# A change to a kernel

A Trainium2 kernel in raw Bass. Each change is traced through the code before it is run; then its result is given, and at the end why.

## The inputs

From the reference program:

~~~python
kernel_name = 'mk_adaln_d1_jaxref_r4_82917f'
_drawn_inputs = setup_inputs
def setup_inputs(seed: int=0):
    np.random.seed(seed)
    _w = jnp.asarray
    def _L0_attn_setup():
        import jax, jax.numpy as jnp
        import numpy as np
        B, S, DIN, DIM = (1, 1024, 256, 256)
        NH, NKV = (16, 4)
        HD = DIM // NH
        GS = NH // NKV
        key = jax.random.key(seed)
        ks = jax.random.split(key, 5)
        def w(k, shape, fan_in):
            return jax.random.normal(k, shape, jnp.float32) * fan_in ** (-0.5)
        return {'x': jax.random.normal(ks[0], (B, S, DIN), jnp.float32), 'wq': w(ks[1], (DIM, DIN), DIN), 'wk': w(ks[2], (NKV * HD, DIN), DIN), 'wv': w(ks[3], (NKV * HD, DIN), DIN), 'wo': w(ks[4], (DIM, DIM), DIM)}
    _L0_attn_in = _L0_attn_setup()
    def _L0_ffn_setup():
        import jax, jax.numpy as jnp
        import numpy as np
        HIDDEN = 256
        INTER = 1024
        key = jax.random.key(seed)
        k1, k2, k3, k4, k5 = jax.random.split(key, 5)
        hidden_states = jax.random.normal(k1, (4, 512, HIDDEN), dtype=jnp.float32)
        W1 = jax.random.normal(k2, (HIDDEN, INTER), dtype=jnp.float32) * (1.0 / np.sqrt(HIDDEN))
        b1 = jax.random.normal(k3, (INTER,), dtype=jnp.float32) * 0.02
        W2 = jax.random.normal(k4, (INTER, HIDDEN), dtype=jnp.float32) * (1.0 / np.sqrt(INTER))
        b2 = jax.random.normal(k5, (HIDDEN,), dtype=jnp.float32) * 0.02
        return {'hidden_states': hidden_states, 'W1': W1, 'b1': b1, 'W2': W2, 'b2': b2}
    _L0_ffn_in = _L0_ffn_setup()
    _L0_c = _w((lambda *s: np.random.randn(*s).astype(np.float32) * 0.05)(2, 256))
    _L0_wmod = _w((lambda *s: np.random.randn(*s).astype(np.float32) * 0.05)(256, 6 * 256) * 256 ** (-0.5))
    _d = {'L0_attn_x': _L0_attn_in['x'], 'L0_attn_wq': _L0_attn_in['wq'], 'L0_attn_wk': _L0_attn_in['wk'], 'L0_attn_wv': _L0_attn_in['wv'], 'L0_attn_wo': _L0_attn_in['wo'], 'L0_ffn_W1': _L0_ffn_in['W1'], 'L0_ffn_b1': _L0_ffn_in['b1'], 'L0_ffn_W2': _L0_ffn_in['W2'], 'L0_ffn_b2': _L0_ffn_in['b2'], 'L0_c': _L0_c, 'L0_wmod': _L0_wmod}
    _x0 = _d['L0_attn_x']
    _d['L0_attn_x'] = jax.random.normal(jax.random.fold_in(jax.random.key(seed), 1), (2, 2048, 256), dtype=_x0.dtype)
    del _x0
    return _d
def setup_inputs(seed=0):
    import zlib
    import numpy as np
    out = dict(_drawn_inputs(seed))
    spreads = {}
    factors = {'L0_ffn_b1': 8.0, 'L0_ffn_b2': 8.0}
    for name, (base, spread) in spreads.items():
        noise = np.random.default_rng([zlib.crc32(name.encode()), seed]).standard_normal(out[name].shape)
        drawn = base * np.exp(spread * noise) if base else spread * noise
        out[name] = jnp.asarray(drawn.astype(out[name].dtype))
    for name, factor in factors.items():
        out[name] = (out[name] * factor).astype(out[name].dtype)
    return out
~~~

## The kernel

This version passes the check below. Parts that the changes do not touch are left out, as marked.

~~~python
from contextlib import ExitStack
import numpy as np
import concourse.bass as bass
from concourse import mybir
F32 = mybir.dt.float32
F32R = mybir.dt.float32r
BF16 = mybir.dt.bfloat16
ACT = mybir.ActivationFunctionType
ALU = mybir.AluOpType
AX_X = mybir.AxisListType.X
B, S, D = 2, 2048, 256
HEADS, GROUPS, HD = 16, 4, 16
GH = HEADS // GROUPS
INTER = 1024
EPS = 1e-5
SCALE = float(HD) ** -0.5
P = 128
CHUNK = 512
CT = CHUNK // P
CHUNKS = S // CHUNK
TILES = S // P
DH = D // P
MT = INTER // P
HALF_HEADS = HEADS // DH
Q_PARTS = (0, 0, 0, 1, 1, 2)
K_PARTS = (0, 1, 2, 0, 1, 0)
ROWS = len(Q_PARTS) * HD
SHIFT_ROWS = ROWS + 2
VW = 32
RING = 3
BEGUN = 1
DMA = 16
NEG = -3.0e38
BANKS = 8
MISC = 7
SCORE_BANKS = (0, 1, 2)
MAX_BANKS = (3, 4, 5)
OUT_BANK = 6
SPLIT = ("q", "kv", "up")
PIECES = {"q": DH, "kv": DH, "wo": 2, "up": DH, "down": MT}
LEAD = 2.8
SCALES = 6
PROBS = 3
VALUES = 1.9
XN = 1
def columns(c, j):
    return CHUNK - max(0, j - CT * c) * P
def te_time(step):
    if step[0] == "scores":
        return columns(step[1], step[3])
    if step[0] == "values":
        return 4 * columns(step[1], step[3])
    if step[0] == "fill":
        return (3 if step[1] in SPLIT else 4) * CHUNK if step[1] in PIECES else 2 * CHUNK
    return 0
def ve_time(step):
    _, c, _, _, i, k = step
    return CHUNK + 64 if k < c else (i + 1) * P + 64
WINDOW = 16
HOP = 150
ROW_DMA = 2300
class Model:
    def __init__(self):
        self.pe = self.act = self.dve = self.pool = 0.0
        self.done = {}
        self.exps, self.frees, self.scored = [], [], {}
        self.bank = 0.0
    def get(self, *key):
        return self.done.get(key, float("inf"))
    def ready(self, step):
        kind = step[0]
# ... lines 72 to 102 left out
        if kind in ("xn1", "xn2"):
# ... lines 104 to 108 left out
        _, what, c, n, piece = step
        when = [self.bank + HOP if piece == 0 else 0]
        if what in ("xT", "hT"):
# ... lines 112 to 127 left out
    def on_act(self, width, ready):
        self.act = max(self.act, ready + HOP) + 52 + 0.83 * width
        return self.act
    def on_dve(self, width, ready):
        self.dve = max(self.dve, ready + HOP) + 65 + 1.04 * width
        return self.dve
    def take(self, step):
        kind, ready = step[0], self.ready(step)
# ... lines 136 to 163 left out
        elif kind in ("ln1", "ln2"):
# ... lines 165 to 167 left out
        elif kind in ("xn1", "xn2"):
# ... lines 169 to 207 left out
    for place, step in enumerate(plan):
# ... lines 209 to 213 left out
        _, _, q = min((max(model.ready(q[-1][1]), model.pe), q[-1][0], n) for n, q in enumerate(queues)
                      if q and q[-1][0] <= first + WINDOW)
# ... lines 216 to 218 left out
def make_plan():
    def fill(what, c, count):
        return [("fill", what, c, n, p) for n in range(count) for p in range(PIECES.get(what, 1))]
    def maxima(c, g):
        return [("max", c, g, m, i, k) for m in range(GH) for i in range(CT) for k in range(c + 1)]
    def project(c):
        steps = fill("kv", c, 1) + fill("q", c, 1) + [("middle", "kv", c, 0)]
        return steps + fill("q", c, DH)[DH:] + [("middle", "q", c, 0)] + fill("v", c, 1) + [("middle", "q", c, 1)]
    def stats(kind, c):
        return [(kind, c, i) for i in range(CT)]
# ... lines 229 to 233 left out
    def spread(steps, begin, end):
        for n, step in enumerate(steps):
            placed.append((begin + (n + 0.5) * (end - begin) / len(steps), len(placed), step))
# ... lines 237 to 293 left out
        middle.insert(spot, ("scale", n))
    middle = [("load", CHUNKS - 1), ("load_back",), ("shifts", 1)] + fit(middle)
    end = CHUNKS - 1
    maxima_0 = maxima(0, 0)
    loads = [("load", c) for c in range(CHUNKS - 1)]
    rows = [("negmax", 0, 0), ("maxrows", 0, 0)]
    intro = loads + stats("ln1", 0) + fill("mod", 0, 1) + [("shifts", 0)] + stats("xn1", 0) + fill("xT", 0, DH)
    intro += [("split", "qkv")] + project(0) + fill("gate", 0, B) + [("split", "up")] + maxima_0 + rows
    turn = {}
    for ahead_too in (True, False):
        def ahead(steps):
            return steps if ahead_too else []
        up, down = fill("up", end, MT), fill("down", end, CT // 2)
        steps = ahead(loads + stats("ln1", 0) + [("shifts", 0)]) + [("fill", "oT", *rounds[-1], 0)]
# ... lines 308 to 316 left out
def ends(step):
    return step[0] == "fill" and step[4] == PIECES.get(step[1], 1) - 1
class Tally:
    def __init__(self, sections, count, base=0, chosen=None):
        self.base, self.upto, total = base, [], []
        for sec, steps in enumerate(sections):
            upto, sum_ = {}, 0
            for step in steps:
                sum_ += count(step) if count else step in chosen[sec]
                upto[step] = sum_
            self.upto.append(upto)
            total.append(sum_)
        self.intro, self.body = total[0], total[1]
    def value(self, sec, b, k):
        if sec == INTRO:
            return self.base + k
        return b * self.body + (self.intro + self.base + k)
    def before(self, sec, b):
        return self.value(sec, b, 0)
    def at(self, sec, b, step, plus=0):
        return self.value(sec, b, self.upto[sec][step] + plus)
INTRO, BODY, LAST = range(3)
def banks(sections):
    found, ring = [], (MISC,) + SCORE_BANKS
    for steps in sections:
        units = [n for n, s in enumerate(steps) if s[0] == "values"]
        here, turn = {}, 0
        for n, step in enumerate(steps):
            if step[0] == "fill" and step[:4] not in here:
                beside = units and n < units[-1]
                here[step[:4]] = MISC if beside else ring[turn % len(ring)]
                turn += not beside
        found.append(here)
    return found
def adaln_block(nc, x, w_q, w_kv, w_o, w_up, b_up, w_down, b_down, cond, w_mod, out):
# ... lines 352 to 356 left out
    def steps(kind, *rest):
        return lambda s: s[:1 + len(rest)] == (kind, *rest)
    def tally(select, by=1, base=0):
        return Tally(sections, lambda s: by if select(s) else 0, base)
    def last_tile(s, *kinds):
        return s[0] in kinds and s[2] == CT - 1
    def splits(s):
        return ends(s) and s[1] in ("q", "kv")
    def column(s):
        return s[3] if s[1] == "q" else DH
    fills = tally(ends, base=BEGUN)
    drains = []
    for bank in range(BANKS):
# ... lines 370 to 380 left out
    lns = tally(lambda s: last_tile(s, "ln1", "ln2"), 3)
    norms = tally(lambda s: last_tile(s, "ln1", "ln2"))
    rstds = tally(lambda s: last_tile(s, "ln1", "ln2"), 2)
    xns = tally(lambda s: last_tile(s, "xn1", "xn2"))
# ... lines 385 to 391 left out
    shifted = [tally(steps("shifts", n)) for n in range(2)]
    with ExitStack() as ctx:
        def sb(name, shape, dt=F32):
            return ctx.enter_context(nc.sbuf_tensor(name, shape, dt))
        def sem(name):
            return ctx.enter_context(nc.semaphore(name))
        psum = ctx.enter_context(nc.psum_tensor("psum", [P, BANKS, CHUNK], F32))
        wq = [sb(f"wq{n}", [P, DH, D], F32R) for n in range(2)]
        wkv = [sb(f"wkv{n}", [P, DH, P], F32R) for n in range(2)]
        wup = [sb(f"wup{n}", [P, DH, INTER], F32R) for n in range(2)]
        bup = sb("bup", [P, MT])
# ... lines 403 to 405 left out
        cnd = sb("cnd", [P, DH, B])
# ... lines 407 to 410 left out
        mod = sb("mod", [P, 2, 2 * DH, B])
        shifts = sb("shifts", [P, 2, 2 * DH])
        gate = sb("gate", [P, B, 2 * D])
# ... lines 414 to 419 left out
        stats = sb("stats", [P, CT, 6])
# ... lines 421 to 439 left out
        probs = sb("probs", [P, PROBS, GH, CHUNK])
        o_sb = sb("o_sb", [P, CHUNK])
        inv_sum = sb("inv_sum", [P, CT, GH])
        ctx_tok = sb("ctx_tok", [P, CT, GROUPS, GH * HD])
        ctxT = sb("ctxT", [P, DH, CHUNK])
        relu = sb("relu", [P, MT, CHUNK])
        wmod = relu[:, 0:6, :].rearrange("p m n -> p (m n)").rearrange("p (k n) -> p k n", k=DH)
        gate_pos, gate_abs = relu[:, 6, :], relu[:, 7, :]
        wup_raw = probs[:, 0].rearrange("p h n -> p (h n)").rearrange("p (k n) -> p k n", k=DH)
        wq_raw = probs[:, 1, 0].rearrange("p (k n) -> p k n", k=DH)
        wkv_raw = probs[:, 1, 1, 0:DH * P].rearrange("p (k n) -> p k n", k=DH)
        s_cond = sem("cond_loaded")
        s_bup = sem("bup_loaded")
        s_wmod = sem("wmod_loaded")
        s_wq = sem("wq_loaded")
        s_wup = sem("wup_loaded")
        s_wback = sem("w_back_loaded")
        s_x = [sem(f"x_loaded{c}") for c in range(CHUNKS)]
        s_stack = [sem(f"stack_loaded{n}") for n in range(DH + 1)]
        s_negrow = sem("neg_rows_in_stack")
        s_out = [sem(f"out_stored{c}") for c in range(CHUNKS)]
        s_fill = sem("fill_ready")
# ... lines 462 to 476 left out
        s_mod = sem("mod_ready")
        s_shifts = [sem(f"shifts{n}_ready") for n in range(2)]
        s_gate = sem("gate_steps")
# ... lines 480 to 486 left out
        s_w_hi = sem("weight_high_part_ready")
        s_w = sem("weight_parts_ready")
# ... lines 489 to 495 left out
        def unit_columns(c, j):
            return max(0, j - CT * c) * P
        def slices(m, n=P):
            return slice(m * n, (m + 1) * n)
        def fill_end(what, c, n):
            return ("fill", what, c, n, PIECES.get(what, 1) - 1)
        def shape_oT(bank):
            return psum[:, bank, :].rearrange("p (i m v) -> p i m v", i=CT, m=GH)
        def batch_of(sec, b, step):
            ahead = step[0] == "shifts" and step[1] == 0 or step[0] == "ln1" and step[1] == 0 \
                or step[0] == "load" and step[1] < CHUNKS - 1
            return b + 1 if sec == BODY and ahead else b
        def ring_wait(eng, semaphore, tally, sec, b, n):
            eng.wait_ge(semaphore, tally.value(sec, b, max(n + 1, RING)))
        def wait_drained(eng, sec, b, what, c, n):
            bank = bank_in[sec][("fill", what, c, n)]
            eng.wait_ge(s_drained[bank], drains[bank].at(sec, b, fill_end(what, c, n)))
        def wait_filled(eng, sec, b, step):
            eng.wait_ge(s_fill, fills.at(sec, b, step))
        def wait_apart(eng, semaphore, value):
            eng.wait_ge(semaphore, value)
            eng.sem_inc(s_apart, 1)
        def split_weights(which):
            return [(wkv, wkv_raw), (wq, wq_raw)] if which == "qkv" else [(wup, wup_raw)]
        block = ctx.enter_context(nc.Block())
        @block.sync
        def _(sp):
            for s in s_out + s_stack + [s_negrow]:
                sp.sem_inc(s, DMA)
            for s in s_drained + [s_fill, s_o]:
                sp.sem_inc(s, BEGUN)
            def emit(sec, b):
                for step in sections[sec]:
                    kind = step[0]
                    if kind == "load_back":
                        sp.wait_ge(s_fill, fills.before(sec, b))
                        sp.dma_start(wo_g[:], w_o.rearrange("(k p) n -> p k n", p=P)).then_inc(s_wback, DMA)
                        sp.dma_start(bdown_g[:], b_down.partition_broadcast(P)).then_inc(s_wback, DMA)
                        sp.dma_start(wdown_g[:], w_down.rearrange("(k p) n -> p k n", p=P)).then_inc(s_wback, DMA)
                    elif kind == "load":
                        c, of = step[1], batch_of(sec, b, step)
                        sp.wait_ge(s_out[c], 2 * DMA * of + DMA)
                        sp.dma_start(xs[:, c], x[bass.ds(of, 1), slices(c, CHUNK), :]
                                     .rearrange("a (t p) d -> p (a t) d", p=P)).then_inc(s_x[c], DMA)
                    elif splits(step) or kind == "middle":
                        what, c = step[1:3]
                        n = column(step)
                        parts = Q_PARTS if n < DH else K_PARTS
                        ready = ((0, s_hi),) if splits(step) else ((1, s_mid), (2, s_lo))
                        for p, written in ready:
                            sp.wait_ge(written, projections.at(sec, b, fill_end(*step[1:4])))
                            for r in (r for r, q in enumerate(parts) if q == p):
                                if n < DH:
                                    sp.dma_start(q_stack[slices(r, HD), c % 2, slices(n, HALF_HEADS), :],
                                                 part[p][:, n, :]).then_inc(s_stack[n], DMA)
                                else:
                                    sp.dma_start(k_stack[slices(r, HD), :, slices(c, CHUNK)],
                                                 part[p][P // 2:P, n, :]).then_inc(s_stack[n], DMA)
                    elif kind == "maxrows":
                        _, c, g = step
                        sp.wait_ge(s_max_free, frees.at(sec, b, step))
                        sp.dma_start(q_stack[ROWS:SHIFT_ROWS, c % 2, slices(g, GH), :],
                                     neg_rows[:]).then_inc(s_negrow, DMA)
                    elif ends(step) and step[1] == "down":
                        _, _, c, n, _ = step
                        wait_drained(sp, sec, b, "down", c, n)
                        sp.dma_start(out[bass.ds(b, 1), slices(2 * c + n, CHUNK // 2), :]
                                     .rearrange("a (t p) d -> p (a t) d", p=P),
                                     xs[:, c, slices(n, 2), :]).then_inc(s_out[c], DMA)
            emit(INTRO, 0)
            with sp.Fori(0, B - 1) as b:
                emit(BODY, b)
            emit(LAST, B - 1)
            for c in range(CHUNKS):
                sp.wait_ge(s_out[c], 2 * DMA * B + DMA)
        @block.gpsimd
        def _(pool):
# ... lines 573 to 584 left out
            nc.gpsimd.memset(values[:], 1.0).then_inc(s_const, 1)
            pool.wait_ge(s_const, 7)
            pool.wait_ge(s_cexp, 1)
            nc.gpsimd.tensor_scalar(cnd_r[:], cnd_e[:], 1.0, None, ALU.add).then_inc(s_csteps, 1)
            pool.wait_ge(s_csteps, 1)
            nc.gpsimd.tensor_tensor(cnd_e[:], cnd_r[:], mone[:], ALU.pow).then_inc(s_csteps, 1)
            pool.wait_ge(s_csteps, 2)
            nc.gpsimd.tensor_tensor(silu[:], cnd[:], cnd_e[:], ALU.mult).then_inc(s_silu, 1)
            pool.wait_ge(s_silu, 1)
            nc.gpsimd.tensor_copy(silu_rep[:], silu[:].unsqueeze(3).to_broadcast([P, DH, B, P])).then_inc(s_rep, 1)
            def emit(sec, b):
                for step in sections[sec]:
                    kind = step[0]
                    if last_tile(step, "ln1", "ln2"):
                        pool.wait_ge(s_var, norms.at(sec, b, step))
                        nc.gpsimd.tensor_tensor(rstd[:], var_eps[:], mhalf[:], ALU.pow).then_inc(s_rstd, 1)
                        pool.wait_ge(s_rstd, rstds.at(sec, b, step, -1))
                        nc.gpsimd.tensor_tensor(shift[:], neg_mean[:], rstd[:], ALU.mult).then_inc(s_rstd, 1)
                    elif last_tile(step, "xn2"):
                        c = step[1]
                        pool.wait_ge(s_xn, xns.at(sec, b, step))
                        if c == 0:
                            pool.wait_ge(s_scaled, scaled.at(sec, b, ("scale", 1)))
                        nc.gpsimd.tensor_tensor(xs[:, c], xs[:, c],
                                                bdown_g[:].unsqueeze(1).to_broadcast([P, CT, D]),
                                                ALU.add).then_inc(s_bias, 1)
                    elif kind == "scale":
                        n = step[1]
                        if n == 0:
                            pool.wait_ge(s_gate, 5 * B)
                            wait_apart(pool, s_wback, 3 * DMA * b + 3 * DMA)
                        ga, gb = (gate[:, bass.ds(b, 1), slices(k, D)] for k in range(2))
                        if n == 0:
                            nc.gpsimd.tensor_tensor(wo_g[:], wo_g[:], ga.to_broadcast([P, DH, D]),
                                                    ALU.mult).then_inc(s_scaled, 1)
                        elif n == 1:
                            nc.gpsimd.tensor_tensor(bdown_g[:].unsqueeze(1), bdown_g[:].unsqueeze(1), gb,
                                                    ALU.mult).then_inc(s_scaled, 1)
                        else:
                            k = slices(n - 2, MT // (SCALES - 2))
                            nc.gpsimd.tensor_tensor(wdown_g[:, k, :], wdown_g[:, k, :],
                                                    gb.to_broadcast([P, MT // (SCALES - 2), D]),
                                                    ALU.mult).then_inc(s_scaled, 1)
                    elif kind == "middle":
                        n = column(step)
                        pool.wait_ge(s_mid, projections.at(sec, b, fill_end(*step[1:])))
                        nc.gpsimd.tensor_tensor(part[2][:, n, :], rest[:, n, :], part[1][:, n, :],
                                                ALU.subtract).then_inc(s_lo, 1)
                    elif kind == "scores" and step[1:4] in diagonal and step[4] % 2:
                        _, c, g, j, h = step
                        u, first = unit_no[(c, g, j)], unit_columns(c, j)
                        wait_apart(pool, s_exp, exps.at(sec, b, step))
                        p = probs[:, u % PROBS, h - 1:h + 1, first:first + P]
                        nc.gpsimd.affine_select(out=p, in_=p, compare_op=ALU.is_ge, fill=0.0, base=0,
                                                pattern=[[0, 2], [1, P]],
                                                channel_multiplier=-1).then_inc(s_masked, 1)
            emit(INTRO, 0)
            with pool.Fori(0, B - 1) as b:
                emit(BODY, b)
            emit(LAST, B - 1)
        @block.scalar
        def _(act):
            for k in range(DH):
                act.dma_start(cnd[:, k, :], cond[slices(k), :]).then_inc(s_cond, DMA)
            for w, src, done in ((wmod, w_mod, s_wmod), (wq_raw, w_q, s_wq), (wkv_raw, w_kv, s_wq), (wup_raw, w_up, s_wup)):
                act.dma_start(w, src.rearrange("(k p) n -> p k n", p=P)).then_inc(done, DMA)
            act.dma_start(bup[:], b_up).then_inc(s_bup, DMA)
            act.sem_inc(s_exp, RING)
            act.wait_ge(s_cond, DH * DMA)
            nc.scalar.activation(cnd_e[:], cnd[:], ACT.Exp, scale=-1.0).then_inc(s_cexp, 1)
            def split_high(sec, b, step, n):
                act.wait_ge(s_stack[n], stacks[n].at(sec, b, step, -DMA * len(Q_PARTS)))
                wait_filled(act, sec, b, step)
                bank = bank_in[sec][step[:4]]
                nc.scalar.activation(part[0][:, n, :], psum[:, bank, :], ACT.Copy).then_inc(s_hi, 1)
            def emit(sec, b):
                for step in sections[sec]:
                    kind = step[0]
                    if kind == "scores":
                        _, c, g, j, h = step
                        u, first = unit_no[(c, g, j)], unit_columns(c, j)
                        n = u * GH + h
                        act.wait_ge(s_scores, scores.at(sec, b, step))
                        nc.scalar.activation(probs[:, u % PROBS, h, first:], psum[:, SCORE_BANKS[n % RING], first:],
                                             ACT.Exp, scale=SCALE).then_inc(s_exp, 1)
                    elif kind in ("xn1", "xn2"):
                        _, c, i = step
                        if i == 0:
                            act.wait_ge(s_rstd, rstds.at(sec, b, ("ln" + kind[2], c, CT - 1)))
                            act.wait_ge(s_fill, fills.at(sec, b, step))
                        last = nc.scalar.activation(xn[:, i, :], xs[:, c, i, :], ACT.Identity,
                                                    scale=rstd[:, i:i + 1], bias=shift[:, i:i + 1])
                        if i == CT - 1:
                            last.then_inc(s_xn, 1)
                    elif kind == "values" and step[3] == CT * (step[1] + 1) - 1:
                        act.wait_ge(s_pv, rounds.at(sec, b, step))
                        nc.scalar.activation(o_sb[:], psum[:, OUT_BANK, :], ACT.Copy).then_inc(s_o, 1)
                    elif kind == "split":
                        if step[1] == "qkv":
                            act.wait_ge(s_wq, 2 * DMA)
                        else:
                            act.wait_ge(s_wup, DMA)
                            act.wait_ge(s_bup, DMA)
                        for parts, raw in split_weights(step[1]):
                            nc.scalar.activation(parts[0][:], raw, ACT.Copy).then_inc(s_w_hi, 1)
                    elif kind == "middle":
                        wait_drained(act, sec, b, *step[1:])
                        n = column(step)
                        nc.scalar.activation(part[1][:, n, :], rest[:, n, :], ACT.Copy).then_inc(s_mid, 1)
                    if not ends(step):
                        continue
                    _, what, c, n, _ = step
                    bank = bank_in[sec][step[:4]]
                    src, done = psum[:, bank, :], s_drained[bank]
                    if what in ("xT", "hT"):
                        norm = ("xT", "hT").index(what)
                        if c == 0:
                            act.wait_ge(s_shifts[norm], shifted[norm].at(sec, b, ("shifts", norm)))
                        wait_filled(act, sec, b, step)
                        nc.scalar.activation(hT[:, n, :], src, ACT.Identity, scale=shifts[:, norm, DH + n:DH + n + 1],
                                             bias=shifts[:, norm, n:n + 1]).then_inc(done, 1)
                        wait_drained(act, sec, b, what, c, n)
                        nc.scalar.activation(h_parts[0][:, n, :], hT[:, n, :], ACT.Copy).then_inc(s_h_hi, 1)
                    elif what == "q":
                        split_high(sec, b, step, n)
                    elif what == "kv":
                        wait_filled(act, sec, b, step)
                        nc.scalar.activation(vT[:], psum[0:P // 2, bank, :], ACT.Copy).then_inc(s_vT, 1)
                        split_high(sec, b, step, DH)
                    elif what == "ctxT":
                        wait_filled(act, sec, b, step)
                        nc.scalar.activation(ctxT[:, n, :], src, ACT.Copy).then_inc(done, 1)
                    elif what == "up":
                        wait_filled(act, sec, b, step)
                        nc.scalar.activation(relu[:, n, :], src, ACT.Relu, bias=bup[:, n:n + 1]).then_inc(done, 1)
            emit(INTRO, 0)
            with act.Fori(0, B - 1) as b:
                emit(BODY, b)
            emit(LAST, B - 1)
        @block.vector
        def _(dve):
            dve.sem_inc(s_max_free, RING)
            pair_of_ones = float(np.array([0x3F803F80], np.uint32).view(np.float32)[0])
            nc.vector.memset(k_stack[ROWS:SHIFT_ROWS, :, :].bitcast(F32), pair_of_ones).then_inc(s_const, 1)
            def emit(sec, b):
                for step in sections[sec]:
                    kind = step[0]
                    if kind == "max":
# ... lines 733 to 736 left out
                        if k < c:
                            dve.wait_ge(s_max_ready, maxes.at(sec, b, step))
                            nc.vector.tensor_reduce(to, psum[:, bank, :], AX_X, ALU.max).then_inc(s_max_free, 1)
                        else:
                            wide = (i + 1) * P
                            wait_apart(dve, s_max_ready, maxes.at(sec, b, step))
                            nc.vector.tensor_tensor_reduce(scratch[:, n % RING, 0:wide], psum[:, bank, 0:wide],
                                                           causal[:, CHUNK - wide:], 1.0, NEG, ALU.add, ALU.max,
                                                           to).then_inc(s_max_free, 1)
                    elif kind == "negmax":
                        _, c, g = step
# ... lines 748 to 750 left out
                        dve.wait_ge(s_neg, negs.at(sec, b, step, -2))
                        nc.vector.tensor_copy(neg_parts[:, 0], neg_max[:]).then_inc(s_neg, 1)
                        dve.wait_ge(s_neg, negs.at(sec, b, step, -1))
                        nc.vector.tensor_tensor(neg_parts[:, 1], neg_max[:], neg_parts[:, 0],
                                                ALU.subtract).then_inc(s_neg, 1)
                    elif kind == "maxrows":
                        _, c, g = step
                        n = maxes.upto[sec][step] - 1
                        dve.wait_ge(s_negrow, negrows.at(sec, b, step, -DMA))
                        dve.wait_ge(s_max_ready, maxes.at(sec, b, step))
                        nc.vector.tensor_copy(neg_rows[:], psum[:].bitcast(BF16)[0:2 * GH * CT, MAX_BANKS[n % RING], 0:P])\
                            .then_inc(s_max_free, 1)
                    elif kind in ("ln1", "ln2"):
                        _, c, i = step
                        if kind == "ln1":
                            dve.wait_ge(s_x[c], DMA * batch_of(sec, b, step) + DMA)
                        else:
                            wait_drained(dve, sec, b, "wo", c, i // 2)
                        last = nc.vector.bn_stats(stats[:, i, :], xs[:, c, i, :])
                        if i == CT - 1:
                            last.then_inc(s_ln, 1)
                            wait_apart(dve, s_ln, lns.at(sec, b, step, -2))
                            for t in range(CT):
                                last = nc.vector.bn_aggr(mv[:, t, :], stats[:, t, :])
                            last.then_inc(s_ln, 1)
                            dve.wait_ge(s_ln, lns.at(sec, b, step, -1))
                            nc.vector.tensor_scalar(neg_mean[:], mv[:, :, 0], -1.0, None, ALU.mult).then_inc(s_ln, 1)
                            nc.vector.tensor_scalar(var_eps[:], mv[:, :, 1], EPS, None, ALU.add).then_inc(s_var, 1)
                    elif kind == "split":
                        for n, (parts, raw) in enumerate(split_weights(step[1])):
                            dve.wait_ge(s_w_hi, n + 1 if step[1] == "qkv" else 3)
                            nc.vector.tensor_tensor(parts[1][:], raw, parts[0][:].bitcast(F32),
                                                    ALU.subtract).then_inc(s_w, 1)
                    elif kind == "shifts":
                        norm = step[1]
                        if sec == INTRO:
                            dve.wait_ge(s_mod, 2)
                        elif norm == 0:
                            wait_drained(dve, sec, b, "xT", CHUNKS - 1, DH - 1)
                        else:
                            bank = bank_in[BODY][("fill", "hT", CHUNKS - 1, DH - 1)]
# ... lines 792 to 797 left out
                        continue
                    _, what, c, n, _ = step
                    bank = bank_in[sec][step[:4]]
                    done = s_drained[bank]
                    if what == "mod":
                        wait_filled(dve, sec, b, step)
                        of = psum[:, bank, 0:4 * DH * B].rearrange("p (a s e) -> p a s e", a=2, s=2)
                        to = mod[:].rearrange("p a (s h) e -> p a s (h e)", s=2)
                        nc.vector.tensor_copy(to[:, :, 0, :], of[:, :, 0, :]).then_inc(s_mod, 1)
                        nc.vector.tensor_scalar(to[:, :, 1, :], of[:, :, 1, :], 1.0, None, ALU.add).then_inc(s_mod, 1)
                        dve.wait_ge(s_mod, 2)
                        dve.sem_inc(done, 1)
                    elif what == "gate":
                        wait_filled(dve, sec, b, step)
                        if n > 0:
                            dve.wait_ge(s_gate, 5 * n)
                        nc.vector.tensor_scalar(gate_pos, psum[:, bank, :], 0.0, 2.0, ALU.is_ge,
                                                ALU.mult).then_inc(s_gate, 1)
                        nc.vector.tensor_copy(gate[:, n], psum[:, bank, :]).then_inc(s_gate, 1)
                        dve.wait_ge(s_gate, 5 * n + 2)
                        dve.sem_inc(done, 1)
                        nc.vector.scalar_tensor_tensor(gate_abs, gate[:, n], -1.0, gate[:, n], ALU.mult,
                                                       ALU.max).then_inc(s_gate, 1)
                        dve.wait_ge(s_gate, 5 * n + 3)
                        nc.vector.tensor_scalar(gate_abs, gate_abs, 0.25, None, ALU.max).then_inc(s_gate, 1)
                        dve.wait_ge(s_gate, 5 * n + 4)
                        nc.vector.scalar_tensor_tensor(gate[:, n], gate_pos, -1.0, gate_abs, ALU.add,
                                                       ALU.mult).then_inc(s_gate, 1)
                    elif splits(step):
                        n = column(step)
                        dve.wait_ge(s_hi, projections.at(sec, b, step))
                        nc.vector.tensor_tensor(rest[:, n, :], psum[:, bank, :], part[0][:, n, :],
                                                ALU.subtract).then_inc(done, 1)
                    elif what == "v":
                        wait_filled(dve, sec, b, step)
# ... lines 833 to 835 left out
                    elif what == "oT":
                        o = shape_oT(bank)
                        wait_filled(dve, sec, b, step)
                        nc.vector.reciprocal(inv_sum[:], o[:, :, :, HD]).then_inc(s_inv, 1)
                        dve.wait_ge(s_inv, oTs.at(sec, b, step))
                        nc.vector.tensor_tensor(ctx_tok[:, :, n, :].rearrange("p i (m d) -> p i m d", m=GH),
                                                o[:, :, :, 0:HD],
                                                inv_sum[:].unsqueeze(3).to_broadcast([P, CT, GH, HD]),
                                                ALU.mult).then_inc(done, 1)
                    elif what in ("xT", "hT"):
                        dve.wait_ge(s_h_hi, hs.at(sec, b, step))
                        nc.vector.tensor_tensor(h_parts[1][:, n, :], hT[:, n, :], h_parts[0][:, n, :].bitcast(F32),
                                                ALU.subtract).then_inc(s_h, 1)
                    elif what in ("wo", "down"):
                        if what == "down":
# ... lines 851 to 853 left out
                        nc.vector.tensor_tensor(to, psum[:, bank, :].rearrange("p (t d) -> p t d", t=2), to,
                                                ALU.add).then_inc(done, 1)
            emit(INTRO, 0)
            with dve.Fori(0, B - 1) as b:
                emit(BODY, b)
            emit(LAST, B - 1)
        @block.tensor
        def _(pe):
            pe.wait_ge(s_const, 7)
            pe.wait_ge(s_wmod, DMA)
            def split_product(to, w, h, start, stop):
                nc.tensor.matmul(to, w[0], h[0], start=start, stop=False)
                nc.tensor.matmul(to, w[1], h[0], start=False, stop=False)
                return nc.tensor.matmul(to, w[0], h[1], start=False, stop=stop)
            def emit(sec, b):
                for step in sections[sec]:
# ... lines 870 to 903 left out
                    elif kind == "max":
# ... lines 905 to 907 left out
                        if (m, i, k) == (0, 0, 0) and g in (0, GROUPS // DH):
                            half = g // (GROUPS // DH)
                            for what, n_, col in (("q", half, half), ("kv", 0, DH)):
                                pe.wait_ge(s_stack[col], stacks[col].before(sec, b) if c == 0 and g
                                           else stacks[col].at(sec, b, fill_end(what, c, n_)))
                        ring_wait(pe, s_max_free, maxes, sec, b, n)
# ... lines 914 to 928 left out
                    bank = bank_in[sec][step[:4]]
                    to = psum[:, bank, :]
                    if piece == 0:
                        pe.wait_ge(s_drained[bank], drains[bank].at(sec, b, fill_end(what, c, n), -1))
                    if what == "mod":
                        pe.wait_ge(s_silu, 1)
                        for col, (which, half) in enumerate((w, h) for w in (0, 1, 3, 4) for h in range(DH)):
                            for k in range(DH):
                                last = nc.tensor.matmul(to[:, slices(col, B)], wmod[:, k, slices(which * DH + half)],
                                                        silu[:, k, :], start=(k == 0), stop=(k == DH - 1))
                    elif what == "gate":
                        pe.wait_ge(s_rep, 1)
                        for col, which in enumerate((2, 5)):
# ... lines 942 to 945 left out
                    elif what in ("xT", "hT"):
                        pe.wait_ge(s_xn, xns.at(sec, b, ("xn1" if what == "xT" else "xn2", c, CT - 1)))
                        for i in range(CT):
                            last = nc.tensor.transpose(to[:, slices(i)], xn[:, i, slices(n)], ident[:])
                    elif what in ("q", "kv"):
                        if what == "kv":
                            pe.wait_ge(s_h, hs.at(sec, b, fill_end("xT", c, piece)))
                        if what == "kv" and sec == INTRO:
                            pe.wait_ge(s_w, 2)
                        w = [w[:, piece, slices(n)] for w in (wq if what == "q" else wkv)]
                        last = split_product(to, w, [h[:, piece, :] for h in h_parts], piece == 0, piece == DH - 1)
# ... lines 957 to 1000 left out
def kernel(L0_attn_x, L0_attn_wq, L0_attn_wk, L0_attn_wv, L0_attn_wo, L0_ffn_W1, L0_ffn_b1, L0_ffn_W2, L0_ffn_b2,
# ... lines 1002 to 1004 left out
    def by_channel(w, heads):
        return w.reshape(heads, HD, D).transpose(1, 0, 2).reshape(heads * HD, D)
    wq = np.asarray(L0_attn_wq).reshape(DH, HALF_HEADS * HD, D)
    w_q = np.concatenate([by_channel(w, HALF_HEADS) for w in wq], 0).T
    w_kv = np.concatenate([np.asarray(L0_attn_wv), by_channel(np.asarray(L0_attn_wk), GROUPS)], 0).T
# ... lines 1010 to 1017 left out
    args = [nc.dram_tensor(name, a.shape, mybir.dt.from_np(a.dtype), kind="ExternalInput").ap()
            for name, a in arrays.items()]
    out = nc.dram_tensor("out", (B, S, D), F32, kind="ExternalOutput").ap()
# ... lines 1021 to 1024 left out
~~~

## The check

Each version is built for the chip and then run in the instruction-level simulator with its race detector on. The run must end, and the outputs must be finite and agree with the reference within bounds. A version can fail by a data race, a semaphore race, a deadlock, NaN or inf, wrong values, a read of memory that it has not written, or a refusal by the build. The simulator fills memory that was never written with NaN and refuses most reads of bytes that still belong to an earlier tile.

## Change 1, to the kernel above

~~~diff
--- before.py
+++ after.py
@@ -297,8 +297,9 @@
     maxima_0 = maxima(0, 0)
     loads = [("load", c) for c in range(CHUNKS - 1)]
     rows = [("negmax", 0, 0), ("maxrows", 0, 0)]
-    intro = loads + stats("ln1", 0) + fill("mod", 0, 1) + [("shifts", 0)] + stats("xn1", 0) + fill("xT", 0, DH)
-    intro += [("split", "qkv")] + project(0) + fill("gate", 0, B) + [("split", "up")] + maxima_0 + rows
+    intro = loads[:1] + stats("ln1", 0) + [("split", "qkv")] + fill("mod", 0, 1) + [("shifts", 0)] + stats("xn1", 0)
+    intro += fill("xT", 0, DH) + loads[1:] + project(0) + fill("mod", 0, 2)[1:] + fill("gate", 0, B)
+    intro += [("gates",), ("split", "up")] + maxima_0 + rows
     turn = {}
     for ahead_too in (True, False):
         def ahead(steps):
@@ -336,6 +337,7 @@
     def at(self, sec, b, step, plus=0):
         return self.value(sec, b, self.upto[sec][step] + plus)
 INTRO, BODY, LAST = range(3)
+GATE_STEPS = 6
 def banks(sections):
     found, ring = [], (MISC,) + SCORE_BANKS
     for steps in sections:
@@ -444,15 +446,13 @@
         ctxT = sb("ctxT", [P, DH, CHUNK])
         relu = sb("relu", [P, MT, CHUNK])
         wmod = relu[:, 0:6, :].rearrange("p m n -> p (m n)").rearrange("p (k n) -> p k n", k=DH)
-        gate_pos, gate_abs = relu[:, 6, :], relu[:, 7, :]
+        gate_sign, gate_abs = relu[:, 0:B, :], relu[:, B:2 * B, :]
         wup_raw = probs[:, 0].rearrange("p h n -> p (h n)").rearrange("p (k n) -> p k n", k=DH)
         wq_raw = probs[:, 1, 0].rearrange("p (k n) -> p k n", k=DH)
         wkv_raw = probs[:, 1, 1, 0:DH * P].rearrange("p (k n) -> p k n", k=DH)
         s_cond = sem("cond_loaded")
-        s_bup = sem("bup_loaded")
-        s_wmod = sem("wmod_loaded")
-        s_wq = sem("wq_loaded")
-        s_wup = sem("wup_loaded")
+        s_wmod = [sem(f"wmod_loaded{n}") for n in range(2)]
+        s_raw = {which: sem(f"w_{which}_loaded") for which in ("qkv", "up")}
         s_wback = sem("w_back_loaded")
         s_x = [sem(f"x_loaded{c}") for c in range(CHUNKS)]
         s_stack = [sem(f"stack_loaded{n}") for n in range(DH + 1)]
@@ -516,7 +516,7 @@
             eng.wait_ge(semaphore, value)
             eng.sem_inc(s_apart, 1)
         def split_weights(which):
-            return [(wkv, wkv_raw), (wq, wq_raw)] if which == "qkv" else [(wup, wup_raw)]
+            return [(wkv, wkv_raw, w_kv), (wq, wq_raw, w_q)] if which == "qkv" else [(wup, wup_raw, w_up)]
         block = ctx.enter_context(nc.Block())
         @block.sync
         def _(sp):
@@ -537,6 +537,11 @@
                         sp.wait_ge(s_out[c], 2 * DMA * of + DMA)
                         sp.dma_start(xs[:, c], x[bass.ds(of, 1), slices(c, CHUNK), :]
                                      .rearrange("a (t p) d -> p (a t) d", p=P)).then_inc(s_x[c], DMA)
+                    elif kind == "split":
+                        for _, raw, src in split_weights(step[1]):
+                            sp.dma_start(raw, src.rearrange("(k p) n -> p k n", p=P)).then_inc(s_raw[step[1]], DMA)
+                        if step[1] == "up":
+                            sp.dma_start(bup[:], b_up).then_inc(s_raw["up"], DMA)
                     elif splits(step) or kind == "middle":
                         what, c = step[1:3]
                         n = column(step)
@@ -611,7 +616,7 @@
                     elif kind == "scale":
                         n = step[1]
                         if n == 0:
-                            pool.wait_ge(s_gate, 5 * B)
+                            pool.wait_ge(s_gate, GATE_STEPS)
                             wait_apart(pool, s_wback, 3 * DMA * b + 3 * DMA)
                         ga, gb = (gate[:, bass.ds(b, 1), slices(k, D)] for k in range(2))
                         if n == 0:
@@ -625,6 +630,21 @@
                             nc.gpsimd.tensor_tensor(wdown_g[:, k, :], wdown_g[:, k, :],
                                                     gb.to_broadcast([P, MT // (SCALES - 2), D]),
                                                     ALU.mult).then_inc(s_scaled, 1)
+                    elif kind == "gates":
+                        for n in range(B):
+                            wait_drained(pool, sec, b, "gate", 0, n)
+                        nc.gpsimd.tensor_scalar(gate_sign, gate[:], 0.0, 2.0, ALU.is_ge, ALU.mult).then_inc(s_gate, 1)
+                        nc.gpsimd.tensor_scalar(gate_abs, gate[:], -1.0, None, ALU.mult).then_inc(s_gate, 1)
+                        pool.wait_ge(s_gate, 2)
+                        nc.gpsimd.tensor_scalar(gate_sign, gate_sign, -1.0, None, ALU.add).then_inc(s_gate, 1)
+                        nc.gpsimd.tensor_tensor(gate_abs, gate_abs, gate[:], ALU.max).then_inc(s_gate, 1)
+                        pool.wait_ge(s_gate, 4)
+                        nc.gpsimd.tensor_scalar(gate_abs, gate_abs, 0.25, None, ALU.max).then_inc(s_gate, 1)
+                        pool.wait_ge(s_gate, 5)
+                        nc.gpsimd.tensor_tensor(gate[:], gate_sign, gate_abs, ALU.mult).then_inc(s_gate, 1)
+                    elif step == ("split", "up"):
+                        pool.wait_ge(s_w_hi, 3)
+                        nc.gpsimd.tensor_tensor(wup[1][:], wup_raw, wup[0][:].bitcast(F32), ALU.subtract).then_inc(s_w, 1)
                     elif kind == "middle":
                         n = column(step)
                         pool.wait_ge(s_mid, projections.at(sec, b, fill_end(*step[1:])))
@@ -644,13 +664,12 @@
             emit(LAST, B - 1)
         @block.scalar
         def _(act):
-            for k in range(DH):
-                act.dma_start(cnd[:, k, :], cond[slices(k), :]).then_inc(s_cond, DMA)
-            for w, src, done in ((wmod, w_mod, s_wmod), (wq_raw, w_q, s_wq), (wkv_raw, w_kv, s_wq), (wup_raw, w_up, s_wup)):
-                act.dma_start(w, src.rearrange("(k p) n -> p k n", p=P)).then_inc(done, DMA)
-            act.dma_start(bup[:], b_up).then_inc(s_bup, DMA)
+            act.dma_start(cnd[:], cond.rearrange("(k p) b -> p k b", p=P)).then_inc(s_cond, DMA)
+            for n, columns_ in enumerate((slice(0, 2 * D), slice(2 * D, 6 * D))):
+                act.dma_start(wmod[:, :, columns_], w_mod.rearrange("(k p) n -> p k n", p=P)[:, :, columns_])\
+                    .then_inc(s_wmod[n], DMA)
             act.sem_inc(s_exp, RING)
-            act.wait_ge(s_cond, DH * DMA)
+            act.wait_ge(s_cond, DMA)
             nc.scalar.activation(cnd_e[:], cnd[:], ACT.Exp, scale=-1.0).then_inc(s_cexp, 1)
             def split_high(sec, b, step, n):
                 act.wait_ge(s_stack[n], stacks[n].at(sec, b, step, -DMA * len(Q_PARTS)))
@@ -680,12 +699,8 @@
                         act.wait_ge(s_pv, rounds.at(sec, b, step))
                         nc.scalar.activation(o_sb[:], psum[:, OUT_BANK, :], ACT.Copy).then_inc(s_o, 1)
                     elif kind == "split":
-                        if step[1] == "qkv":
-                            act.wait_ge(s_wq, 2 * DMA)
-                        else:
-                            act.wait_ge(s_wup, DMA)
-                            act.wait_ge(s_bup, DMA)
-                        for parts, raw in split_weights(step[1]):
+                        act.wait_ge(s_raw[step[1]], 2 * DMA)
+                        for parts, raw, _ in split_weights(step[1]):
                             nc.scalar.activation(parts[0][:], raw, ACT.Copy).then_inc(s_w_hi, 1)
                     elif kind == "middle":
                         wait_drained(act, sec, b, *step[1:])
@@ -714,6 +729,9 @@
                     elif what == "ctxT":
                         wait_filled(act, sec, b, step)
                         nc.scalar.activation(ctxT[:, n, :], src, ACT.Copy).then_inc(done, 1)
+                    elif what == "gate":
+                        wait_filled(act, sec, b, step)
+                        nc.scalar.activation(gate[:, n], src, ACT.Copy).then_inc(done, 1)
                     elif what == "up":
                         wait_filled(act, sec, b, step)
                         nc.scalar.activation(relu[:, n, :], src, ACT.Relu, bias=bup[:, n:n + 1]).then_inc(done, 1)
@@ -776,9 +794,9 @@
                             dve.wait_ge(s_ln, lns.at(sec, b, step, -1))
                             nc.vector.tensor_scalar(neg_mean[:], mv[:, :, 0], -1.0, None, ALU.mult).then_inc(s_ln, 1)
                             nc.vector.tensor_scalar(var_eps[:], mv[:, :, 1], EPS, None, ALU.add).then_inc(s_var, 1)
-                    elif kind == "split":
-                        for n, (parts, raw) in enumerate(split_weights(step[1])):
-                            dve.wait_ge(s_w_hi, n + 1 if step[1] == "qkv" else 3)
+                    elif step == ("split", "qkv"):
+                        for n, (parts, raw, _) in enumerate(split_weights("qkv")):
+                            dve.wait_ge(s_w_hi, n + 1)
                             nc.vector.tensor_tensor(parts[1][:], raw, parts[0][:].bitcast(F32),
                                                     ALU.subtract).then_inc(s_w, 1)
                     elif kind == "shifts":
@@ -801,28 +819,11 @@
                     done = s_drained[bank]
                     if what == "mod":
                         wait_filled(dve, sec, b, step)
-                        of = psum[:, bank, 0:4 * DH * B].rearrange("p (a s e) -> p a s e", a=2, s=2)
-                        to = mod[:].rearrange("p a (s h) e -> p a s (h e)", s=2)
-                        nc.vector.tensor_copy(to[:, :, 0, :], of[:, :, 0, :]).then_inc(s_mod, 1)
-                        nc.vector.tensor_scalar(to[:, :, 1, :], of[:, :, 1, :], 1.0, None, ALU.add).then_inc(s_mod, 1)
-                        dve.wait_ge(s_mod, 2)
+                        of = psum[:, bank, 0:2 * DH * B].rearrange("p (s h e) -> p s h e", s=2, h=DH)
+                        nc.vector.tensor_copy(mod[:, n, 0:DH], of[:, 0]).then_inc(s_mod, 1)
+                        nc.vector.tensor_scalar(mod[:, n, DH:], of[:, 1], 1.0, None, ALU.add).then_inc(s_mod, 1)
+                        dve.wait_ge(s_mod, 2 * n + 2)
                         dve.sem_inc(done, 1)
-                    elif what == "gate":
-                        wait_filled(dve, sec, b, step)
-                        if n > 0:
-                            dve.wait_ge(s_gate, 5 * n)
-                        nc.vector.tensor_scalar(gate_pos, psum[:, bank, :], 0.0, 2.0, ALU.is_ge,
-                                                ALU.mult).then_inc(s_gate, 1)
-                        nc.vector.tensor_copy(gate[:, n], psum[:, bank, :]).then_inc(s_gate, 1)
-                        dve.wait_ge(s_gate, 5 * n + 2)
-                        dve.sem_inc(done, 1)
-                        nc.vector.scalar_tensor_tensor(gate_abs, gate[:, n], -1.0, gate[:, n], ALU.mult,
-                                                       ALU.max).then_inc(s_gate, 1)
-                        dve.wait_ge(s_gate, 5 * n + 3)
-                        nc.vector.tensor_scalar(gate_abs, gate_abs, 0.25, None, ALU.max).then_inc(s_gate, 1)
-                        dve.wait_ge(s_gate, 5 * n + 4)
-                        nc.vector.scalar_tensor_tensor(gate[:, n], gate_pos, -1.0, gate_abs, ALU.add,
-                                                       ALU.mult).then_inc(s_gate, 1)
                     elif splits(step):
                         n = column(step)
                         dve.wait_ge(s_hi, projections.at(sec, b, step))
@@ -860,7 +861,6 @@
         @block.tensor
         def _(pe):
             pe.wait_ge(s_const, 7)
-            pe.wait_ge(s_wmod, DMA)
             def split_product(to, w, h, start, stop):
                 nc.tensor.matmul(to, w[0], h[0], start=start, stop=False)
                 nc.tensor.matmul(to, w[1], h[0], start=False, stop=False)
@@ -932,7 +932,8 @@
                         pe.wait_ge(s_drained[bank], drains[bank].at(sec, b, fill_end(what, c, n), -1))
                     if what == "mod":
                         pe.wait_ge(s_silu, 1)
-                        for col, (which, half) in enumerate((w, h) for w in (0, 1, 3, 4) for h in range(DH)):
+                        pe.wait_ge(s_wmod[n], DMA)
+                        for col, (which, half) in enumerate((3 * n + w, h) for w in range(2) for h in range(DH)):
                             for k in range(DH):
                                 last = nc.tensor.matmul(to[:, slices(col, B)], wmod[:, k, slices(which * DH + half)],
                                                         silu[:, k, :], start=(k == 0), stop=(k == DH - 1))
~~~

### Trace

1. Hunks in the diff's order:
   - intro: one `load` first, `("split","qkv")` before `mod`, a second `mod` fill, new `("gates",)`.
   - `GATE_STEPS = 6`.
   - aliases: `gate_sign` = relu[0:2], `gate_abs` = relu[2:4]. Semaphores: `s_wmod[2]` and `s_raw` replace `s_wmod`, `s_wq`, `s_wup`, `s_bup`.
   - `split_weights` returns the DRAM source as well.
   - sync queue: raw weights and `bup` are loaded at `split`.
   - gpsimd: `scale` waits for `GATE_STEPS`; new `gates` block; the low part of `("split","up")`.
   - scalar: `cnd` in one DMA, `wmod` in two, new split waits, a copy that drains each `gate` fill.
   - vector: only `("split","qkv")`; `mod` per n; the gate block removed.
   - tensor: the wait on `s_wmod` moves into `mod`.

2. Intro banks. The ring is (7,0,1,2), and no fill is beside values in the intro. The order is mod0 7, xT0 0, xT1 1, kv 2, q0 7, q1 0, v 1, mod1 2, gate0 7, gate1 0. Piece 0 of each waits on `s_drained[bank]`. The lines that build `drains` are left out, so other increments in those tallies are not visible. Each intro fill shown still has one drain.

3. `mod`. Does n=1 read the right columns? `3 * n + w` gives which 0,1 and then 3,4. Which 0,1 span columns 0..511, the first DMA; 3,4 span 768..1279, the second. `s_wmod[n]` is waited at 16 each. Four columns of B=2 give 8 values, and `2 * DH * B` = 8. `of` has shape [P,2,2,2], and `of[:,0]` fits `mod[:, n, 0:DH]`. `s_mod` reaches 2, then 4; `shifts` 0 needs 2 and reads the n=0 half. The vector queue passes the wait for 4 before the body's `shifts` 1. Gate matmuls read which 2 and 5, both in the second DMA, and the tensor queue has waited for it at mod1. This holds.

4. Raw loads. `s_raw["qkv"]` takes wkv and wq, 2*16 = 32; `s_raw["up"]` takes wup and bup, also 32. The scalar queue waits for `2 * DMA`, the full sum in both cases, so partial counts cannot mislead. The `cnd` DMA is one transfer and is awaited at 16. `bup` is later read by the scalar engine, after its own wait. Closed.

5. Can the new intro order deadlock? Sync issues load 0, then the qkv raw loads, with no wait on later work. The scalar split needs only those; the vector split needs `s_w_hi` 1 and 2; kv needs `s_w` 2. The gpsimd `middle` steps precede `gates`, which needs the scalar drains of gate0 and gate1. The scalar queue reaches these before its `split up`. No cycle appears in the printed lines.

6. `gates` arithmetic. Increments 1 and 2 write the sign times 2 and -gate; the wait for 2 precedes their reuse. Increments 3 and 4 write sign-1 and max(-gate, gate). The wait for 4, the clamp (5), the wait for 5, then the product (6). The total of 6 equals `GATE_STEPS`. Each gpsimd core works on its own partitions and the waits are present anyway. All operands are in SBUF; the PSUM read moved to the scalar engine, and GpSimd has no path to PSUM (the Trainium skill's PSUM page).

7. `gate_sign` and `gate_abs` lie on `wmod`, relu[0:6]. Are they written while matmuls still read? `wait_drained(pool, ..., "gate", 0, n)` for n=0 and 1 follows the scalar copy, which follows the fill of the last gate matmul. Matmuls complete in program order on the tensor engine, so mod0 and mod1 are finished too. The later relu writes by `up` sit behind `wo`, whose weights `scale` multiplies only after `s_gate` 6; the tensor-side wait on `s_scaled` is in lines left out, but the vector-side data chain is unchanged by this diff.

8. `s_w` now has two incrementers. Can the gpsimd increment satisfy the kv wait for 2? The gpsimd subtract follows `gates`, which follows gate fills, which follow kv on the tensor queue, already past `s_w` 2. Ordered, so no mixed count.

9. The moved subtract reads `wup_raw`, which is `probs[:, 0]`, all 4*512 = 2048 floats per partition, which is 2*1024. Who writes those bytes next? The scalar engine at unit 0: `probs[:, u % PROBS, h, first:]` with u=0, c=0, h=0, first=0, hence `probs[:,0,0,0:512]`. Its only printed wait is `act.wait_ge(s_scores, ...)`.

10. What ordered this before the change? The vector queue did the subtract at `("split","up")`, ahead of `maxima_0`, `negmax` and `maxrows`. VectorE is a strict FIFO (the Trainium skill's PSUM page), and a later vector instruction starts after the pipeline drains. The first scores use `q_stack` rows fed by `neg_rows`, written by the vector engine at `maxrows` and carried by sync. So the exp of unit 0 was downstream of the vector read through the data itself.

11. What orders it now? After `("split","up")` the intro has only `maxima_0` and `rows`. Gpsimd takes no part in `max`, `negmax` or `maxrows` in the printed branches. The subtract's only signal is `s_w` 3. Its natural waiter is the tensor queue's `up`, whose lines are left out; `up` of a chunk comes after that chunk's attention, hence after unit 0. The scalar engine's own `split up` read precedes its exp in its queue, but says nothing about the gpsimd read that begins after it. Gpsimd's `affine_select` on slot 0 follows in its queue, yet it waits for the exp rather than holding it back, and `scale` also comes later.

12. Could a left-out line close it? The tensor `scores` branch is left out. Unchanged code there would have needed no `s_w` wait, since the vector chain of step 10 sufficed. A wait on drains of bank 0 reaches the scalar copy of gate1, not the gpsimd subtract. Nothing printed closes it.

13. Is the overlap real in time? Gpsimd first runs six operations on 1024 elements, then a two-input one on 2048; the Trainium skill measures about 4.5 µs for that size and the chain before it adds several µs. The other side is 16 reductions of at most 512, a few copies and a row DMA of roughly 2 µs. The two spans are comparable, so the exp can overwrite `wup_raw` before it is read.

14. Ranking. Counts, shapes and the deadlock question close on printed lines; the aliases on relu rest in part on lines left out. The remaining fault is the unordered pair: the gpsimd read of `probs[:,0]` against the scalar exp writing it. The race detector should report this; corrupted low weight parts would only be its consequence. The residual doubt is an unseen wait in the tensor `scores` lines. The forecast is a data race.

Verdict before the run: it fails with a data race (chance of passing: 14 in 100).

### Result

The version was refused by the build.

~~~text
AssertionError: tensor_tensor on nc.gpsimd: max with in0 dt.float32, in1 dt.float32 and out dt.float32 has no Pool-engine datapath: with a floating-point out the Pool engine runs only pow, or add, subtract and mult on floating-point inputs (neuron-cc: NCC_IBIR766 "the Pool engine only supports pow/add/subtract/mult for float TensorTensor", or NCC_IXCG966 / NCC_IXCG083 when in0 is a 32- or 64-bit integer); use nc.vector.tensor_tensor
  line 1022, in kernel: adaln_block(nc, *args, out)
  line 576, in adaln_block: @block.gpsimd
  line 661, in _: emit(INTRO, 0)
  line 640, in emit: nc.gpsimd.tensor_tensor(gate_abs, gate_abs, gate[:], ALU.max).then_inc(s_gate, 1)
~~~

## Trying a fix

The message refuses `max` in `nc.gpsimd.tensor_tensor` on float32 operands: its line 640, the fourth increment of the new `gates` block. With floating-point output, that call supports only pow, add, subtract and mult. The change set this off by moving gate arithmetic from VectorE; step 6 checked order and PSUM, not the operation. The repair can supply the absolute value on GpSimd: `gate_sign` times `gate[:]` does so once the sign is ±1. The negation disappears, leaving five increments, so `GATE_STEPS` becomes 5. No other printed GpSimd tensor_tensor uses `max`. Step 11's hidden fault also needs closing: nothing printed orders the GpSimd read of `wup_raw` before unit 0's exp. ScalarE can wait for `s_w` 3 once after its intro, leaving the work on GpSimd.

~~~diff
--- before.py
+++ after.py
@@ -338,5 +338,5 @@
         return self.value(sec, b, self.upto[sec][step] + plus)
 INTRO, BODY, LAST = range(3)
-GATE_STEPS = 6
+GATE_STEPS = 5
 def banks(sections):
     found, ring = [], (MISC,) + SCORE_BANKS
@@ -635,11 +635,11 @@
                             wait_drained(pool, sec, b, "gate", 0, n)
                         nc.gpsimd.tensor_scalar(gate_sign, gate[:], 0.0, 2.0, ALU.is_ge, ALU.mult).then_inc(s_gate, 1)
-                        nc.gpsimd.tensor_scalar(gate_abs, gate[:], -1.0, None, ALU.mult).then_inc(s_gate, 1)
+                        pool.wait_ge(s_gate, 1)
+                        nc.gpsimd.tensor_scalar(gate_sign, gate_sign, -1.0, None, ALU.add).then_inc(s_gate, 1)
                         pool.wait_ge(s_gate, 2)
-                        nc.gpsimd.tensor_scalar(gate_sign, gate_sign, -1.0, None, ALU.add).then_inc(s_gate, 1)
-                        nc.gpsimd.tensor_tensor(gate_abs, gate_abs, gate[:], ALU.max).then_inc(s_gate, 1)
+                        nc.gpsimd.tensor_tensor(gate_abs, gate_sign, gate[:], ALU.mult).then_inc(s_gate, 1)
+                        pool.wait_ge(s_gate, 3)
+                        nc.gpsimd.tensor_scalar(gate_abs, gate_abs, 0.25, None, ALU.max).then_inc(s_gate, 1)
                         pool.wait_ge(s_gate, 4)
-                        nc.gpsimd.tensor_scalar(gate_abs, gate_abs, 0.25, None, ALU.max).then_inc(s_gate, 1)
-                        pool.wait_ge(s_gate, 5)
                         nc.gpsimd.tensor_tensor(gate[:], gate_sign, gate_abs, ALU.mult).then_inc(s_gate, 1)
                     elif step == ("split", "up"):
@@ -737,4 +737,5 @@
                         nc.scalar.activation(relu[:, n, :], src, ACT.Relu, bias=bup[:, n:n + 1]).then_inc(done, 1)
             emit(INTRO, 0)
+            act.wait_ge(s_w, 3)
             with act.Fori(0, B - 1) as b:
                 emit(BODY, b)
~~~

The product of gate and its ±1 sign is the exact absolute value, using a permitted operation, and every dependent step waits for its producer. The five increments match `GATE_STEPS`. The ScalarE wait precedes the first exp; its third increment needs only intro work that ScalarE has already issued, so it adds no cycle. The remaining risks are the scalar-form `max` on GpSimd, which the build had not reached, and order resting on left-out lines. Chance of passing: 77 in 100.

The patched version passed the check.

The pass confirms that the build accepts the product and the scalar `max`, and that five increments suffice; the patched version was not run on a chip. The patch cures the refusal. No run tested `act.wait_ge(s_w, 3)` alone, so its need is unproven. "precedes the first exp": the exp writing `cnd_e` comes earlier. The third increment of `s_w` also rests on intro work of TensorE, VectorE and GpSimd, not only on work that ScalarE has issued.

## Why change 1 failed

The deciding rule comes from the message: which two-tensor operations Pool runs depends on the dtypes of the output and the inputs. `gate` and `relu` are allocated with the default `F32`, and the assertion came while the kernel was being built, so no schedule or value mattered. Before the change, `nc.vector.scalar_tensor_tensor(gate_abs, gate[:, n], -1.0, gate[:, n], ALU.mult, ALU.max)` took this maximum on the Vector engine, which protected it.

On a chip. The build refuses this version, so no program exists and nothing reaches a chip.

The trace in hindsight. Step 6 went wrong. It checked the arithmetic and counts of `gates`, and tested legality only by memory: "All operands are in SBUF". It did not ask whether Pool runs `ALU.max` on two float32 tensors. The printed code gave a prompt to ask: Pool's printed `tensor_tensor` calls before the change use only pow, mult, subtract and add, and the maximum was being moved off `nc.vector`.

Step 14 therefore named the wrong fault for this run: the forecast was a data race, and the result was a refusal by the build. The race of steps 9 to 13 was not run, since the build stopped first. The patched version orders that pair with `act.wait_ge(s_w, 3)` after the intro, so its pass does not show whether the race was there.

Step 10 leaned on the drain between vector instructions, but a next vector instruction that is not held starts earlier.

To carry over. When elementwise work moves from the Vector engine to Pool, check each operation of every two-tensor instruction against what Pool runs for that dtype: per the message, a floating-point output allows only pow, or add, subtract and mult on floating-point inputs. Do this before tracing semaphores.
